# A change to a kernel

A Trainium2 kernel in Tile for eight cores. Each change is traced through the code before it is run; then its result is given, and at the end why.

## The inputs

From the reference program:

~~~python
kernel_name = 'mk_vit_tower_cls_d1_tok_img1024_r4_4debcc'
~~~

The reference program's inputs, by name, type and shape, before any split over the cores:

~~~text
x: bfloat16 [4, 1, 512, 256]
cls_tok: bfloat16 [1, 1, 256]
L0_tok_w_qkv: bfloat16 [768, 256]
L0_tok_b_qkv: bfloat16 [768]
L0_tok_w_out: bfloat16 [256, 256]
L0_tok_b_out: bfloat16 [256]
L0_attn_Wq: bfloat16 [256, 256]
L0_attn_Wk: bfloat16 [256, 256]
L0_attn_Wv: bfloat16 [256, 256]
L0_attn_Wo: bfloat16 [256, 256]
L0_attn_gn_weight: bfloat16 [256]
L0_attn_gn_bias: bfloat16 [256]
L0_ffn_U1: bfloat16 [256, 64]
L0_ffn_V1: bfloat16 [64, 1024]
L0_ffn_b1: bfloat16 [1024]
L0_ffn_U2: bfloat16 [1024, 64]
L0_ffn_V2: bfloat16 [64, 256]
L0_ffn_b2: bfloat16 [256]
~~~

## The kernel

This version passes the check below.

~~~python
import contextlib
import numpy as np
import ml_dtypes
from concourse import mybir
import concourse.bass as bass
AF = mybir.ActivationFunctionType
ALU = mybir.AluOpType
AX = mybir.AxisListType
BF = mybir.dt.bfloat16
F32 = mybir.dt.float32
GROUPS = [list(range(8))]
EPS = 1e-5
def input_shard_spec():
    return {"x": (("core_a", "core_b"), None, None, None)}
def _tables():
    g = 1.0 - np.exp(np.linspace(np.log(1.0 / 32.0), np.log(1.0 / 512.0), 8).astype(np.float32))
    g = g.astype(np.float32).astype(np.float64)
    p = np.arange(128)
    j = np.arange(1, 257)
    gf = np.stack([g[p // 32], g[4 + p // 32]], 1)
    gq = gf[:, :, None] ** j[None, None, :]
    gk = gf[:, :, None] ** (-j[None, None, :])
    gqk = np.stack([gq, gk], 2)
    gcol = np.repeat(g, 32)
    jt = 1 + p[:, None] + 128 * np.arange(2)[None, :]
    gkt = gcol[None, None, :] ** (-jt[:, :, None])
    gend = gf ** 256
    bones = np.kron(np.eye(4), np.ones((32, 32))) / (513.0 * 32.0)
    mean = np.full((128, 128), 1.0 / 256.0)
    f32 = np.concatenate([a.reshape(128, -1) for a in (gqk, gkt, gend, bones, mean)], 1).astype(np.float32)
    causal = (np.arange(128)[None, :] >= p[:, None]).astype(np.float32)
    bm = np.kron(np.eye(4), np.ones((32, 32)))
    b16 = np.concatenate([causal, bm], 1).astype(ml_dtypes.bfloat16)
    return f32, b16
def kernel(tc, ins, outs):
    nc = tc.nc
    out = outs[0]
    f32np, b16np = _tables()
    cf_d = nc.inline_tensor(f32np, name="cf32")
    cb_d = nc.inline_tensor(b16np, name="cb16")
    ET = mybir.EngineType
    with (
        tc.sbuf_pool(name="sb", bufs=1) as sb,
        tc.sbuf_pool(name="pp", bufs=12) as pp,
        tc.psum_pool(name="po", bufs=1) as po,
        tc.manual_schedule(engines={ET.PE, ET.Activation, ET.DVE, ET.SP}),
    ):
        warm = sb.tile([128, 512], BF, name="warm")
        nc.vector.memset(warm[:], 0.0)
        xT = sb.tile([128, 2, 512], BF, name="xT")
        w0 = sb.tile([128, 256], BF, name="w0")
        wrow = ins["L0_tok_w_qkv"].rearrange("(h c) d -> h c d", c=48)
        nc.sync.dma_start(out=w0[:], in_=wrow[0:4, 0:32])
        nc.sync.dma_start_transpose(out=xT[:], in_=ins["x"][0, 0])
        bq = sb.tile([1, 16, 32], BF, name="bq")
        bv = sb.tile([128, 16, 16], BF, name="bv")
        bsrc = ins["L0_tok_b_qkv"].rearrange("(o h c) -> o h c", o=1, c=48)
        nc.vector.memset(bq[:], 0.0)
        nc.scalar.dma_start(out=bq[:, :, 0:16], in_=bsrc[:, :, 0:16])
        nc.scalar.dma_start(out=bv[:], in_=bsrc[:, :, 32:48].broadcast_to((128, 16, 16)))
        wT = sb.tile([128, 96, 16], BF, name="wT")
        nc.sync.dma_start_transpose(out=wT[:], in_=wrow.rearrange("h c d -> h (c d)"))
        wqkv = wT[:].rearrange("p (c t) h -> p c t h", t=2)
        oT = sb.tile([128, 5, 2, 256], BF, name="oT")
        woutT, wkT, wvT, wqT, woT = [oT[:, i] for i in range(5)]
        for i, n in enumerate(["L0_tok_w_out", "L0_attn_Wk", "L0_attn_Wv", "L0_attn_Wq", "L0_attn_Wo"]):
            nc.sync.dma_start_transpose(out=oT[:, i], in_=ins[n][:, :])
        borow = sb.tile([1, 256], BF, name="borow")
        nc.sync.dma_start(out=borow[:], in_=ins["L0_tok_b_out"].rearrange("(o n) -> o n", o=1))
        clsT = sb.tile([128, 2], BF, name="clsT")
        nc.sync.dma_start(out=clsT[:], in_=ins["cls_tok"].rearrange("a b (t p) -> p (a b t)", p=128))
        cf = sb.tile([128, f32np.shape[1]], F32, name="cf")
        nc.sync.dma_start(out=cf[:], in_=cf_d[:, :])
        cb = sb.tile([128, 256], BF, name="cb")
        nc.sync.dma_start(out=cb[:], in_=cb_d[:, :])
        gnw = sb.tile([128, 2, 2], BF, name="gnw")
        nc.sync.dma_start(out=gnw[:, :, 0], in_=ins["L0_attn_gn_weight"].rearrange("(t p) -> p t", p=128))
        nc.sync.dma_start(out=gnw[:, :, 1], in_=ins["L0_attn_gn_bias"].rearrange("(t p) -> p t", p=128))
        cls4 = sb.tile([4, 256], BF, name="cls4")
        nc.sync.dma_start(out=cls4[:], in_=ins["cls_tok"][0].broadcast_to((4, 256)))
        u1 = sb.tile([128, 2, 64], BF, name="u1")
        nc.sync.dma_start(out=u1[:], in_=ins["L0_ffn_U1"].rearrange("(t p) r -> p t r", p=128))
        v1 = sb.tile([65, 1024], BF, name="v1")
        nc.sync.dma_start(out=v1[0:64], in_=ins["L0_ffn_V1"][:, :])
        nc.sync.dma_start(out=v1[64:65], in_=ins["L0_ffn_b1"].rearrange("(o n) -> o n", o=1))
        u2 = sb.tile([128, 8, 64], BF, name="u2")
        nc.sync.dma_start(out=u2[:], in_=ins["L0_ffn_U2"].rearrange("(t p) r -> p t r", p=128))
        v2 = sb.tile([65, 256], BF, name="v2")
        nc.sync.dma_start(out=v2[0:64], in_=ins["L0_ffn_V2"][:, :])
        nc.sync.dma_start(out=v2[64:65], in_=ins["L0_ffn_b2"].rearrange("(o n) -> o n", o=1))
        gqk = cf[:, 0:1024].rearrange("p (g s j) -> p g s j", g=2, s=2)
        gkt = cf[:, 1024:1536].rearrange("p (t j) -> p t j", t=2)
        gend = cf[:, 1536:1538]
        bones = cf[:, 1538:1666]
        mones = cf[:, 1666:1794]
        causal = cb[:, 0:128]
        bmask = cb[:, 128:256].rearrange("p (i e) -> p i e", i=4)
        idn_t = sb.tile([128, 128], BF, name="idn")
        nc.gpsimd.memset(idn_t[:], 0.0)
        nc.gpsimd.affine_select(
            out=idn_t[:], in_=idn_t[:], compare_op=ALU.not_equal, fill=1.0, base=0, pattern=[[-1, 128]], channel_multiplier=1
        )
        idn = idn_t[:]
        ones = sb.tile([1, 256], BF, name="ones")
        nc.vector.memset(ones[:], 1.0)
        wqk0 = sb.tile([128, 2, 144], BF, name="wqk0")
        nc.vector.memset(wqk0[:, :, 128:144], 0.0)
        tiny = sb.tile([1, 4], F32, name="tiny")
        nc.vector.memset(tiny[:], 0.0)
        epst = sb.tile([128, 1], F32, name="epst")
        nc.vector.memset(epst[:], EPS)
        pidv = nc.vector.partition_id()
        qm = sb.tile([128, 1], F32, name="qm")
        nc.vector.tensor_reduce(out=qm[:], in_=idn.rearrange("p (i s c) -> p s i c", s=2, c=16)[:, 0], op=ALU.add, axis=AX.XY)
        nhalf = sb.tile([128, 8], F32, name="nhalf")
        nc.gpsimd.memset(nhalf[:], -0.5)
        vaug = sb.tile([128, 4, 16, 17], BF, name="vaug")
        nc.gpsimd.memset(vaug[:, :, :, 16:17], 1.0)
        st = sb.tile([128, 17, 2, 32], BF, name="st")
        nc.gpsimd.memset(st[:, 0:1], 0.0)
        pT = sb.tile([65, 260], BF, name="pT")
        qT2 = sb.tile([65, 260], BF, name="qT2")
        nc.gpsimd.memset(pT[64:65], 1.0)
        nc.gpsimd.memset(qT2[64:65], 1.0)
        y0s = sb.tile([128, 8, 2, 2], F32, name="y0s")
        nc.gpsimd.memset(y0s[:], 0.0)
        nc.scalar.activation(tiny[:, 0:1], epst[0:1], AF.Exp)
        xo = sb.tile([128, 2, 256], BF, name="xo")
        qT = sb.tile([128, 4, 256], BF, name="qT")
        kT = sb.tile([128, 4, 512], BF, name="kT")
        woS = sb.tile([128, 2, 256], BF, name="woS")
        gnb = sb.tile([128, 2, 128], BF, name="gnb")
        on = sb.tile([128, 2, 256], BF, name="on")
        rec = sb.tile([128, 2, 16], F32, name="rec")
        kv0 = sb.tile([1, 2, 256], BF, name="kv0")
        y0 = sb.tile([128, 2], F32, name="y0")
        pools = {}
        att = contextlib.ExitStack()
        pools["X"] = att.enter_context(tc.psum_pool(name="px", bufs=1))
        pools["S"] = att.enter_context(tc.psum_pool(name="ps", bufs=3))
        def D(shape, dt=F32):
            return pools["S"].tile(shape, dt, name="S", tag="S")
        def X(shape, dt=F32):
            return pools["X"].tile(shape, dt, name="X", tag="X")
        ob = po.tile([128, 512], F32, name="ob")
        o_ps = ob[:, 0:272].rearrange("p (h c) -> p h c", c=17)
        cols_seen = [0.0]
        def mm(o, lhsT, rhs, **kw):
            n = 1
            for d in rhs.shape[1:]:
                n *= d
            cols_seen[0] += n * rhs.shape[0] / 128 * (0.25 if o.shape[0] == 32 else 1)
            nc.tensor.matmul(o, lhsT=lhsT, rhs=rhs, **kw)
        def tr(o, src, ident):
            cols_seen[0] += ident.shape[-1] * src.shape[0] / 128
            nc.tensor.transpose(o, src, ident)
        def fill(n, dst=None):
            dst = pools["F"] if dst is None else dst
            for _ in range(n):
                nc.tensor.matmul(dst, lhsT=warm[:, 0:128], rhs=warm[:, 0:256], start=True, stop=True, skip_group_check=True)
        def k_proj(g):
            t = X([128, 512])
            for dt in range(2):
                if g == 0:
                    mm(t[:], lhsT=wqk0[:, dt, 16:144], rhs=xT[:, dt], start=dt == 0, stop=dt == 1)
                else:
                    for i in range(4):
                        mm(
                            t[32 * i : 32 * i + 32], lhsT=wqkv[:, 16:48, dt, 4 * g + i], rhs=xT[:, dt], start=dt == 0, stop=dt == 1, skip_group_check=True
                        )
            if g == 0:
                nc.scalar.copy(kT[:, g], t[:])
            else:
                nc.vector.tensor_copy(kT[:, g], t[:])
        bqc = sb.tile([128, 4], F32, name="bqc")
        def q_bias():
            bp = D([128, 4])
            for g in range(4):
                mm(
                    bp[:, g : g + 1], lhsT=bq[:, 4 * g : 4 * g + 4].rearrange("p h c -> p (h c)"), rhs=ones[:, 0:1], start=True, stop=True
                )
            nc.vector.tensor_copy(bqc[:], bp[:])
        def q_proj(g):
            t = ob[:, 0:256]
            for dt in range(2):
                if g == 0:
                    mm(t, lhsT=wqk0[:, dt, 0:128], rhs=xo[:, dt], start=dt == 0, stop=dt == 1)
                else:
                    for i in range(4):
                        mm(t[32 * i : 32 * i + 32], lhsT=wqkv[:, 0:32, dt, 4 * g + i], rhs=xo[:, dt], start=dt == 0, stop=dt == 1, skip_group_check=True)
            nc.vector.tensor_scalar(out=qT[:, g], in0=t, scalar1=bqc[:, g : g + 1], scalar2=qm[:], op0=ALU.add, op1=ALU.mult)
        def v_proj(t2):
            vp = (X([128, 512])[:] if t2 == 0 else ob[:]).rearrange("p (t c h) -> p t c h", t=2, c=16)
            for tt in range(2):
                t = 2 * t2 + tt
                for dt in range(2):
                    mm(vp[:, tt], lhsT=xT[:, dt, t * 128 : t * 128 + 128], rhs=wqkv[:, 32:48, dt], start=dt == 0, stop=dt == 1)
            nc.vector.tensor_tensor(
                out=vaug[:, 2 * t2 : 2 * t2 + 2, :, 0:16],
                in0=vp.rearrange("p t c h -> p t h c"),
                in1=bv[:, None].broadcast_to((128, 2, 16, 16)),
                op=ALU.add,
            )
        cT = sb.tile([128, 2], F32, name="cT")
        cmean = sb.tile([128, 1], F32, name="cmean")
        cx = sb.tile([128, 2], F32, name="cx")
        cx2 = sb.tile([128, 2], F32, name="cx2")
        cvar = sb.tile([128, 1], F32, name="cvar")
        crs = sb.tile([128, 1], F32, name="crs")
        cn = sb.tile([128, 2], BF, name="cn")
        q0 = sb.tile([128, 2], BF, name="q0")
        sce = sb.tile([128, 2, 32], F32, name="sce")
        scbd = sb.tile([128, 2, 4, 32], BF, name="scbd")
        def cls_a():
            nc.vector.tensor_copy(cT[:], clsT[:])
            cm = X([128, 2])[:]
            mm(cm, lhsT=mones, rhs=cT[:], start=True, stop=True)
            nc.vector.tensor_reduce(out=cmean[:], in_=cm, op=ALU.add, axis=AX.X)
            nc.vector.tensor_scalar(out=cx[:], in0=cT[:], scalar1=cmean[:], scalar2=None, op0=ALU.subtract)
            nc.vector.tensor_tensor(out=cx2[:], in0=cx[:], in1=cx[:], op=ALU.mult)
        def cls_b():
            cv = X([128, 2])[:]
            mm(cv, lhsT=mones, rhs=cx2[:], start=True, stop=True)
            nc.vector.tensor_reduce(out=cvar[:], in_=cv, op=ALU.add, axis=AX.X)
            nc.vector.tensor_scalar(out=cvar[:], in0=cvar[:], scalar1=EPS, scalar2=None, op0=ALU.add)
            nc.gpsimd.tensor_tensor(out=crs[:], in0=cvar[:], in1=nhalf[:, 0:1], op=ALU.pow)
            nc.gpsimd.tensor_scalar(out=cn[:], in0=cx[:], scalar1=crs[:], scalar2=None, op0=ALU.mult)
        def cls_c():
            c3 = X([128, 512])
            for i, w in enumerate([wkT, wvT]):
                for dt in range(2):
                    mm(c3[0:1, i * 256 : i * 256 + 256], lhsT=cn[:, dt : dt + 1], rhs=w[:, dt], start=dt == 0, stop=dt == 1)
            c4 = X([128, 2])[:]
            for g in range(2):
                for dt in range(2):
                    mm(c4[:, g : g + 1], lhsT=wqT[:, dt, g * 128 : g * 128 + 128], rhs=cn[:, dt : dt + 1], start=dt == 0, stop=dt == 1)
            nc.vector.tensor_copy(kv0[:].rearrange("p i d -> p (i d)"), c3[0:1])
            nc.vector.tensor_copy(q0[:], c4)
        def cls_d():
            sc_ps = X([128, 2, 32])[:]
            for g in range(2):
                for i in range(4):
                    c0 = (4 * g + i) * 32
                    mm(sc_ps[32 * i : 32 * i + 32, g], lhsT=kv0[:, 0, c0 : c0 + 32], rhs=kv0[:, 1, c0 : c0 + 32], start=True, stop=True)
            nc.vector.tensor_copy(st[:, 9], sc_ps)
            nc.gpsimd.tensor_tensor(out=sce[:], in0=st[:, 9], in1=gend[:, :, None].broadcast_to((128, 2, 32)), op=ALU.mult)
            nc.gpsimd.tensor_copy(st[:, 10:17], st[:, 9:10].broadcast_to((128, 7, 2, 32)))
            nc.gpsimd.tensor_tensor(
                out=scbd[:],
                in0=st[:, 9, :, None, :].broadcast_to((128, 2, 4, 32)),
                in1=bmask[:, None].broadcast_to((128, 2, 4, 32)),
                op=ALU.mult,
            )
        def cls_e():
            y0p = X([128, 2])[:]
            for g in range(2):
                mm(y0p[:, g : g + 1], lhsT=scbd[:, g].rearrange("p i e -> p (i e)"), rhs=q0[:, g : g + 1], start=True, stop=True)
            nc.vector.tensor_copy(y0[:], y0p)
            nc.gpsimd.tensor_copy(y0s[:, 0::2, :, 0], y0[:, None].broadcast_to((128, 4, 2)))
            nc.gpsimd.tensor_tensor(
                out=y0s[:, 0::2, :, 1], in0=y0[:, None].broadcast_to((128, 4, 2)), in1=y0[:, None].broadcast_to((128, 4, 2)), op=ALU.mult
            )
            for g in range(2):
                nc.gpsimd.tensor_scalar(out=woS[:, g], in0=woT[:, g], scalar1=gnw[:, g, 0:1], scalar2=None, op0=ALU.mult)
            nc.gpsimd.tensor_copy(gnb[:], gnw[:, :, 1:2].broadcast_to((128, 2, 128)))
        wm = D([128, 512])
        for _ in range(4):
            mm(wm[:], lhsT=warm[:, 0:128], rhs=warm[:], start=True, stop=True)
        wp = D([128, 2, 128], BF)
        for dt in range(2):
            tr(wp[:, dt], w0[:, dt * 128 : dt * 128 + 128], idn)
        nc.vector.tensor_copy(wqk0[:, :, 0:128], wp[:])
        for _ in range(3):
            mm(wm[:], lhsT=warm[:, 0:128], rhs=warm[:], start=True, stop=True)
        nc.vector.tensor_copy(xo[:], xT[:, :, bass.ds((pidv % 2) * 256, 256)])
        k_proj(0)
        q_bias()
        q_proj(0)
        P = {}
        def batch(b, target=0):
            qt, g = b // 4, b % 4
            s = [D([128, 2, 4, 128]) for _ in range(2)]
            if target:
                fill(max(0, int(np.ceil((target - cols_seen[0]) / 256.0))), s[0][:, 0, 0:2])
            cols_seen[0] = 0.0
            for kt in range(4):
                for i in range(4):
                    r = 32 * i
                    mm(
                        s[i // 2][:, i % 2, kt],
                        lhsT=kT[r : r + 32, g, kt * 128 : kt * 128 + 128],
                        rhs=qT[r : r + 32, g, qt * 128 : qt * 128 + 128],
                        start=True,
                        stop=True,
                    )
            for pr in range(2):
                t = pp.tile([128, 2, 4, 128], BF, name="P", tag="P")
                nc.scalar.activation(t[:], s[pr][:], AF.Exp, scale=0.25)
                P[2 * b + pr] = t
        def av(j):
            p = j % 8
            for a in range(2):
                h = 2 * p + a
                for kt in range(4):
                    mm(o_ps[:, h], lhsT=P[j][:, a, kt], rhs=vaug[:, kt, h], start=kt == 0, stop=kt == 3, skip_group_check=True)
        def normalize(qt, h0, h1):
            nc.vector.reciprocal(out=rec[:, qt, h0:h1], in_=o_ps[:, h0:h1, 16])
            nc.vector.tensor_tensor(
                out=on[:, qt].rearrange("p (h c) -> p h c", c=16)[:, h0:h1],
                in0=o_ps[:, h0:h1, 0:16],
                in1=rec[:, qt, h0:h1, None].broadcast_to((128, h1 - h0, 16)),
                op=ALU.mult,
            )
        hbh = sb.tile([128, 2, 256], BF, name="hbh")
        hbl = sb.tile([128, 2, 256], BF, name="hbl")
        hn = sb.tile([128, 2, 256], BF, name="hn")
        onT = sb.tile([128, 2, 256], BF, name="onT")
        hnT = sb.tile([128, 2, 256], BF, name="hnT")
        kt_sb = sb.tile([128, 2, 256], BF, name="kt_sb")
        v_sb = sb.tile([128, 2, 256], BF, name="v_sb")
        qd = sb.tile([128, 2, 2, 256], BF, name="qd")
        A = sb.tile([128, 8, 3, 128], BF, name="A")
        def rstd(var, nm, np_=128, act=False):
            rs = sb.tile([np_, 1], F32, name="rs" + nm)
            if act:
                nc.scalar.activation(rs[:], var, AF.Abs_reciprocal_sqrt, bias=epst[0:np_])
            else:
                nc.gpsimd.tensor_scalar(out=rs[:], in0=var, scalar1=EPS, scalar2=None, op0=ALU.add)
                nc.gpsimd.tensor_tensor(out=rs[:], in0=rs[:], in1=nhalf[0:np_, 0:1], op=ALU.pow)
            return rs
        def stats(src, nm, np_=128):
            st6 = sb.tile([np_, 6], F32, name="st6" + nm)
            nc.vector.bn_stats(out=st6[:], in_=src)
            mv = sb.tile([np_, 2], F32, name="mv" + nm)
            nc.vector.bn_aggr(out=mv[:], in_=st6[:])
            return mv
        def both(dst, src, fast):
            if fast:
                nc.scalar.copy(dst[:, 0], src[:, 0])
                nc.vector.tensor_copy(dst[:, 1], src[:, 1])
            else:
                nc.vector.tensor_copy(dst, src)
        def half_a(qt):
            c = slice(qt * 128, qt * 128 + 128)
            tp = X([128, 2, 128], BF)
            for et in range(2):
                tr(tp[:, et], on[:, qt, et * 128 : et * 128 + 128], idn)
            both(onT[:, :, c], tp[:], qt == 1)
        def half_b0(qt):
            hp = X([128, 256])
            mm(hp[:], lhsT=ones[:, 0:128], rhs=borow[:], start=True, stop=False)
            return hp
        def half_b(qt, hp):
            c = slice(qt * 128, qt * 128 + 128)
            for et in range(2):
                mm(hp[:], lhsT=onT[:, et, c], rhs=woutT[:, et], start=False, stop=et == 1)
            mv = stats(hp[:], f"a{qt}")
            rs = rstd(mv[:, 1:2], f"a{qt}", act=qt == 1)
            if qt == 0:
                nc.vector.tensor_copy(hbh[:, qt], hp[:])
            nc.vector.tensor_scalar(out=hn[:, qt], in0=hp[:], scalar1=mv[:, 0:1], scalar2=rs[:], op0=ALU.subtract, op1=ALU.mult)
            if qt == 1:
                nc.scalar.copy(hbh[:, qt], hp[:])
            nc.vector.tensor_tensor(out=hbl[:, qt], in0=hp[:], in1=hbh[:, qt], op=ALU.subtract)
        def half_c(qt):
            c = slice(qt * 128, qt * 128 + 128)
            tp = X([128, 2, 128], BF)
            for dt in range(2):
                tr(tp[:, dt], hn[:, qt, dt * 128 : dt * 128 + 128], idn)
            both(hnT[:, :, c], tp[:], qt == 1)
        def half_kv(qt):
            c = slice(qt * 128, qt * 128 + 128)
            if qt == 0:
                kvp = X([128, 2, 256])
                kp, vp = kvp[:, 0], kvp[:, 1]
            else:
                kp, vp = X([128, 256])[:], X([128, 256])[:]
            for dt in range(2):
                mm(kp, lhsT=hnT[:, dt, c], rhs=wkT[:, dt], start=dt == 0, stop=dt == 1)
            for dt in range(2):
                mm(vp, lhsT=hnT[:, dt, c], rhs=wvT[:, dt], start=dt == 0, stop=dt == 1)
            nc.vector.tensor_tensor(out=kt_sb[:, qt], in0=kp, in1=gkt[:, qt], op=ALU.mult)
            if qt == 1:
                nc.scalar.copy(v_sb[:, qt], vp)
            else:
                nc.vector.tensor_copy(v_sb[:, qt], vp)
        def half_qk(qt, g):
            c = slice(qt * 128, qt * 128 + 128)
            qp = X([128, 2, 128])
            for i, w in enumerate([wqT, wkT]):
                for dt in range(2):
                    mm(qp[:, i], lhsT=w[:, dt, g * 128 : g * 128 + 128], rhs=hnT[:, dt, c], start=dt == 0, stop=dt == 1)
            nc.vector.tensor_tensor(out=qd[:, g, :, c], in0=qp[:], in1=gqk[:, g, :, c], op=ALU.mult)
        def a00(i):
            s = X([128, 2, 128])
            r = slice(32 * i, 32 * i + 32)
            for g in range(2):
                mm(s[:, g], lhsT=qd[r, g, 1, 0:128], rhs=qd[r, g, 0, 0:128], start=True, stop=True)
            nc.vector.tensor_tensor(out=A[:, i : i + 5 : 4, 0], in0=s[:], in1=causal[:, None].broadcast_to((128, 2, 128)), op=ALU.mult)
        def kq(g):
            k_proj(g)
            q_proj(g)
        k_proj(1)
        batch(0)
        q_proj(1)
        batch(1, 1800)
        k_proj(2)
        q_proj(2)
        batch(2, 2500)
        k_proj(3)
        q_proj(3)
        batch(3, 2500)
        v_proj(0)
        v_proj(1)
        batch(4, 3000)
        cls_a()
        for j in range(4):
            av(j)
        cls_b()
        batch(5, 1900)
        for j in range(4, 8):
            av(j)
        normalize(0, 0, 16)
        cls_c()
        batch(6, 1900)
        cls_d()
        av(8)
        half_a(0)
        av(9)
        hp = half_b0(0)
        half_b(0, hp)
        batch(7, 1900)
        av(10)
        av(11)
        pools["F"] = D([128, 512])[:, 0:256]
        fill(2)
        half_c(0)
        fill(3)
        half_kv(0)
        av(12)
        av(13)
        fill(2)
        half_qk(0, 0)
        half_qk(0, 1)
        av(14)
        normalize(1, 0, 14)
        fill(2)
        av(15)
        cls_e()
        nc.scalar.activation(tiny[:, 1:2], P[15][0:1, 0, 0, 0:1], AF.Abs_reciprocal_sqrt)
        normalize(1, 14, 16)
        fill(2)
        att.close()
        tail = contextlib.ExitStack()
        pools["X"] = tail.enter_context(tc.psum_pool(name="px2", bufs=3, reuse_waits="tile"))
        pools["S"] = tail.enter_context(tc.psum_pool(name="ps2", bufs=2, reuse_waits="tile"))
        pools["F"] = ob[:, 256:512]
        hp = half_b0(1)
        half_a(1)
        fill(2)
        half_b(1, hp)
        a00(0)
        fill(6)
        half_c(1)
        a00(1)
        fill(2)
        half_kv(1)
        a00(2)
        half_qk(1, 0)
        se = X([128, 2, 32])
        for g in range(2):
            for t in range(2):
                for i in range(4):
                    c0 = (4 * g + i) * 32
                    mm(
                        se[32 * i : 32 * i + 32, g],
                        lhsT=kt_sb[:, t, c0 : c0 + 32],
                        rhs=v_sb[:, t, c0 : c0 + 32],
                        start=g == 0 and t == 0,
                        stop=t == 1,
                        skip_group_check=True,
                    )
        se_sb = sb.tile([128, 2, 32], BF, name="se_sb")
        for g in range(2):
            nc.vector.scalar_tensor_tensor(out=se_sb[:, g], in0=se[:, g], scalar=gend[:, g : g + 1], in1=sce[:, g], op0=ALU.mult, op1=ALU.add)
        rs_all = sb.tile([128, 8, 4], F32, name="rs_all")
        with tc.collective(replica_groups=GROUPS, shared_outs=[st[:, 1:9], rs_all[:]], sems=2) as cc:
            inc = cc.remote_dma_broadcast_einops(st[:, 1:9], se_sb[:], remote_sem=cc.sems[0], repeat="R p g e -> S p R g e")
            half_qk(1, 1)
            a00(3)
            for j in range(2):
                s = D([128, 2, 2, 2, 128])
                for g in range(2):
                    for kt in range(2):
                        for a in range(2):
                            r = slice(32 * (2 * j + a), 32 * (2 * j + a) + 32)
                            mm(
                                s[:, a, g, kt], lhsT=qd[r, g, 1, kt * 128 : kt * 128 + 128], rhs=qd[r, g, 0, 128:256], start=True, stop=True
                            )
                Av = A[:].rearrange("p (g j a) t q -> p j a g t q", g=2, j=2)[:, j]
                nc.vector.tensor_tensor(
                    out=Av[:, :, :, 2], in0=s[:, :, :, 1], in1=causal[:, None, None].broadcast_to((128, 2, 2, 128)), op=ALU.mult
                )
                nc.scalar.copy(Av[:, :, :, 1], s[:, :, :, 0])
            fill(4)
            cc.wait_inc(cc.sems[0], inc, acquire=[st[:, 1:9]])
            s0c = sb.tile([128, 2, 32], BF, name="s0c")
            s0bd = sb.tile([128, 2, 4, 32], BF, name="s0bd")
            idx = pidv + 9 - (pidv % 2) * 9
            nc.vector.tensor_copy(s0c[:], st[:].rearrange("p s g e -> p (s g e)")[:, bass.ds(idx * 64, 64)].rearrange("p (g e) -> p g e", g=2))
            nc.vector.tensor_tensor(
                out=s0bd[:],
                in0=s0c[:, :, None, :].broadcast_to((128, 2, 4, 32)),
                in1=bmask[:, None].broadcast_to((128, 2, 4, 32)),
                op=ALU.mult,
            )
            stat = sb.tile([128, 2, 2], F32, name="stat")
            junk = sb.tile([128, 256], BF, name="junk")
            yp = X([128, 2, 256])
            for g in range(2):
                for i in range(4):
                    h = 4 * g + i
                    o_ = yp[32 * i : 32 * i + 32, g]
                    mm(o_, lhsT=v_sb[:, 0, h * 32 : h * 32 + 32], rhs=A[:, h, 0:2], start=g == 0, stop=False, skip_group_check=True)
                    mm(o_[:, 128:256], lhsT=v_sb[:, 1, h * 32 : h * 32 + 32], rhs=A[:, h, 2], start=False, stop=False, skip_group_check=True)
            for g in range(2):
                mm(yp[:, g], lhsT=s0bd[:, g].rearrange("p i e -> p (i e)"), rhs=qd[:, g, 0], start=False, stop=True, skip_group_check=True)
            for g in range(2):
                nc.scalar.activation(junk[:], yp[:, g], AF.Square, accum_out=stat[:, g, 1:2])
            nc.vector.tensor_reduce(out=stat[:, :, 0:1], in_=yp[:], op=ALU.add, axis=AX.X)
            inc = cc.remote_dma_broadcast_einops(rs_all[:], stat[:].rearrange("p g s -> p (g s)"), remote_sem=cc.sems[1], repeat="R p c -> S p R c")
            yb = sb.tile([128, 2, 256], BF, name="yb")
            nc.vector.tensor_copy(yb[:, 0], yp[:, 0])
            nc.scalar.copy(yb[:, 1], yp[:, 1])
            h2 = D([128, 2, 512])[:, :, 0:256]
            gbank = D([128, 8, 128])
            for qt in range(2):
                mm(h2[:, qt], lhsT=idn, rhs=hbh[:, qt], start=True, stop=False, skip_group_check=True)
                mm(h2[:, qt], lhsT=idn, rhs=hbl[:, qt], start=False, stop=False, skip_group_check=True)
                for g in range(2):
                    mm(h2[:, qt], lhsT=gnb[:, g], rhs=woT[:, g], start=False, stop=False, skip_group_check=True)
            gp = X([128, 8, 2, 2])
            mm(gp[:].rearrange("p r g s -> p (r g s)"), lhsT=bones, rhs=y0s[:].rearrange("p r g s -> p (r g s)"), start=True, stop=False)
            fill(8)
            cc.wait_inc(cc.sems[1], inc, acquire=[rs_all[:]])
        mm(gp[:].rearrange("p r g s -> p (r g s)"), lhsT=bones, rhs=rs_all[:].rearrange("p r c -> p (r c)"), start=False, stop=True)
        gs = sb.tile([128, 2, 2], F32, name="gs")
        off = (pidv // 2) * 8
        gpf = gp[:].rearrange("p r g s -> p (r g s)")
        gpair = sb.tile([128, 4, 2, 2], F32, name="gpair")
        gp0 = sb.tile([128, 4, 2, 2], F32, name="gp0")
        nc.vector.tensor_copy(gp0[:], gp[:, 0::2])
        nc.vector.tensor_tensor(out=gpair[:], in0=gp[:, 1::2], in1=gp0[:], op=ALU.add)
        nc.vector.tensor_copy(gs[:].rearrange("p g s -> p (g s)"), gpair[:].rearrange("p b g s -> p (b g s)")[:, bass.ds((pidv // 2) * 4, 4)])
        gv = sb.tile([128, 2], F32, name="gv")
        nc.vector.tensor_tensor(out=gv[:], in0=gs[:, :, 0], in1=gs[:, :, 0], op=ALU.mult)
        nc.vector.tensor_tensor(out=gv[:], in0=gs[:, :, 1], in1=gv[:], op=ALU.subtract)
        gr = sb.tile([128, 2], F32, name="gr")
        nc.scalar.activation(gr[:], gv[:], AF.Abs_reciprocal_sqrt, bias=epst[:])
        yn = sb.tile([128, 2, 256], BF, name="yn")
        for g in range(2):
            nc.vector.tensor_scalar(out=yn[:, g], in0=yb[:, g], scalar1=gs[:, g, 0:1], scalar2=gr[:, g : g + 1], op0=ALU.subtract, op1=ALU.mult)
        gvc = sb.tile([128, 4, 2], F32, name="gvc")
        nc.gpsimd.tensor_tensor(out=gvc[:], in0=gpair[:, :, :, 0], in1=gpair[:, :, :, 0], op=ALU.mult)
        nc.gpsimd.tensor_tensor(out=gvc[:], in0=gpair[:, :, :, 1], in1=gvc[:], op=ALU.subtract)
        nc.gpsimd.tensor_scalar(out=gvc[:], in0=gvc[:], scalar1=EPS, scalar2=None, op0=ALU.add)
        grc = sb.tile([128, 4, 2], F32, name="grc")
        nc.gpsimd.tensor_tensor(out=grc[:], in0=gvc[:], in1=nhalf[:].rearrange("p (b g) -> p b g", g=2), op=ALU.pow)
        yc = sb.tile([128, 2, 4], BF, name="yc")
        yd = sb.tile([128, 4, 2], F32, name="yd")
        nc.gpsimd.tensor_tensor(out=yd[:], in0=y0[:, None].broadcast_to((128, 4, 2)), in1=gpair[:, :, :, 0], op=ALU.subtract)
        nc.gpsimd.tensor_tensor(out=yc[:].rearrange("p g b -> p b g"), in0=yd[:], in1=grc[:], op=ALU.mult)
        hn2 = sb.tile([128, 2, 256], BF, name="hn2")
        hT2 = sb.tile([128, 2, 260], BF, name="hT2")
        G = sb.tile([128, 8, 256], BF, name="G")
        fo = [sb.tile([128, 256], BF, name=f"fo{q}") for q in range(2)]
        allo = [sb.tile([128, 8, 256], BF, name=f"allo{q}") for q in range(2)]
        cols = [slice(0, 128), slice(128, 256), slice(256, 260)]
        mvs = {}
        fill(10)
        for qt in range(2):
            for g in range(2):
                mm(h2[:, qt], lhsT=yn[:, g, cols[qt]], rhs=woS[:, g], start=False, stop=g == 1, skip_group_check=True)
        mvs[0] = stats(h2[:, 0], "b0")
        rs0 = rstd(mvs[0][:, 1:2], "b0", act=True)
        mvs[1] = stats(h2[:, 1], "b1")
        rs1 = rstd(mvs[1][:, 1:2], "b1", act=True)
        nc.scalar.activation(tiny[:, 2:3], rs1[0:1], AF.Gelu_apprx_tanh)
        for qt, rs in enumerate([rs0, rs1]):
            nc.vector.tensor_scalar(out=hn2[:, qt], in0=h2[:, qt], scalar1=mvs[qt][:, 0:1], scalar2=rs[:], op0=ALU.subtract, op1=ALU.mult)
        def tr2(qt):
            tp = X([128, 2, 128], BF)
            for dt in range(2):
                tr(tp[:, dt], hn2[:, qt, dt * 128 : dt * 128 + 128], idn)
            nc.vector.tensor_copy(hT2[:, :, cols[qt]], tp[:])
        def f_u1(qt, n=128):
            fp = X([64, n])
            for dt in range(2):
                mm(fp[:], lhsT=u1[:, dt], rhs=hT2[:, dt, cols[qt]], start=dt == 0, stop=dt == 1)
            nc.vector.tensor_copy(pT[0:64, cols[qt]], fp[:])
        def f_v1(qt):
            gp_ = gbank
            for f in range(8):
                mm(gp_[:, f], lhsT=v1[:, f * 128 : f * 128 + 128], rhs=pT[:, cols[qt]], start=True, stop=True)
            for f in range(0, 8, 4):
                nc.scalar.activation(G[:, f : f + 4, cols[qt]], gp_[:, f : f + 4], AF.Gelu_apprx_tanh)
        def f_u2(qt, n=128):
            q2 = X([64, n])
            for f in range(8):
                mm(q2[:], lhsT=u2[:, f], rhs=G[:, f, cols[qt]] if n == 128 else Gc[:, f], start=f == 0, stop=f == 7)
            nc.vector.tensor_copy(qT2[0:64, cols[qt]], q2[:])
        def f_v2(qt):
            mm(h2[:, qt], lhsT=qT2[:, cols[qt]], rhs=v2[:], start=False, stop=True, skip_group_check=True)
            nc.vector.tensor_copy(fo[qt][:], h2[:, qt])
        hnc = sb.tile([4, 256], BF, name="hnc")
        Gc = sb.tile([128, 8, 4], BF, name="Gc")
        foc = sb.tile([4, 256], BF, name="foc")
        h2c = ob[0:4, 0:256]
        def c_wo():
            mm(h2c, lhsT=idn[0:4, 0:4], rhs=cls4[:], start=True, stop=False, skip_group_check=True)
            for g in range(2):
                mm(h2c, lhsT=gnb[:, g, 0:4], rhs=woT[:, g], start=False, stop=False, skip_group_check=True)
            for g in range(2):
                mm(h2c, lhsT=yc[:, g], rhs=woS[:, g], start=False, stop=g == 1, skip_group_check=True)
        crow = {}
        def c_st():
            mv = stats(h2c, "c", 4)
            rs = rstd(mv[:, 1:2], "c", 4)
            nc.gpsimd.tensor_scalar(out=mv[:, 0:1], in0=mv[:, 0:1], scalar1=rs[:], scalar2=None, op0=ALU.mult)
            crow["ln"] = (mv, rs)
        def c_ln():
            mv, rs = crow["ln"]
            nc.vector.tensor_scalar(out=hnc[:], in0=h2c, scalar1=rs[:], scalar2=mv[:, 0:1], op0=ALU.mult, op1=ALU.subtract)
        def c_tr():
            tp = X([128, 2, 4], BF)
            for dt in range(2):
                tr(tp[:, dt], hnc[:, dt * 128 : dt * 128 + 128], idn[0:4, 0:4])
            nc.vector.tensor_copy(hT2[:, :, 256:260], tp[:])
        def c_v1():
            gc = X([128, 8, 4])
            for f in range(8):
                mm(gc[:, f], lhsT=v1[:, f * 128 : f * 128 + 128], rhs=pT[:, 256:260], start=True, stop=True)
            nc.scalar.activation(Gc[:], gc[:], AF.Gelu_apprx_tanh)
        def c_v2():
            mm(h2c, lhsT=qT2[:, 256:260], rhs=v2[:], start=False, stop=True, skip_group_check=True)
            nc.vector.tensor_copy(foc[:], h2c)
        c_wo()
        fill(6)
        tr2(0)
        tr2(1)
        f_u1(0)
        c_st()
        f_v1(0)
        f_u1(1)
        f_v1(1)
        c_ln()
        f_u2(0)
        with tc.collective(replica_groups=GROUPS, shared_outs=[allo[0][:], allo[1][:]], sems=2) as cc:
            f_v2(0)
            inc = cc.remote_dma_broadcast_einops(allo[0][:], fo[0][:], remote_sem=cc.sems[0], repeat="R p d -> S p R d")
            f_u2(1)
            f_v2(1)
            cc.remote_dma_broadcast_einops(allo[1][:], fo[1][:], remote_sem=cc.sems[1], repeat="R p d -> S p R d")
            c_tr()
            f_u1(2, 4)
            c_v1()
            f_u2(2, 4)
            c_v2()
            for qt in range(2):
                cc.wait_inc(cc.sems[qt], inc, acquire=[allo[qt][:]])
        for qt in range(2):
            for b in range(4):
                eng = [nc.sync, nc.scalar][b % 2]
                dst = out[b, 1:513].rearrange("(c t p) d -> t p c d", c=2, t=2)[qt]
                eng.dma_start(out=dst, in_=allo[qt][:, 2 * b : 2 * b + 2])
            if qt == 0:
                nc.sync.dma_start(out=out[:, 0, :], in_=foc[:])
        tail.close()
~~~

## The check

Each version is built for the chip and then run in the instruction-level simulator with its race detector on. The run must end, and the outputs must be finite and agree with the reference within bounds. A version can fail by a data race, a semaphore race, a deadlock, NaN or inf, wrong values, a read of memory that it has not written, or a refusal by the build. The simulator fills memory that was never written with NaN and refuses most reads of bytes that still belong to an earlier tile. Tile gives a tile its slot at its first write; tiles of one tag take their slots in the order in which the code first writes them, while other ready work may be reordered; a deadlock over slots is found when the kernel is built.

## Change 1, to the kernel above

~~~diff
--- before.py
+++ after.py
@@ -39,6 +39,7 @@
     cf_d = nc.inline_tensor(f32np, name="cf32")
     cb_d = nc.inline_tensor(b16np, name="cb16")
     ET = mybir.EngineType
+    LO, HI = 1e-30, 1e25
     with (
         tc.sbuf_pool(name="sb", bufs=1) as sb,
         tc.sbuf_pool(name="pp", bufs=12) as pp,
@@ -320,8 +321,13 @@
         v_sb = sb.tile([128, 2, 256], BF, name="v_sb")
         qd = sb.tile([128, 2, 2, 256], BF, name="qd")
         A = sb.tile([128, 8, 3, 128], BF, name="A")
+        named = {}
+        def sm(shape, nm):
+            if nm not in named:
+                named[nm] = sb.tile(shape, F32, name=nm)
+            return named[nm]
         def rstd(var, nm, np_=128, act=False):
-            rs = sb.tile([np_, 1], F32, name="rs" + nm)
+            rs = sm([np_, 1], "rs" + nm)
             if act:
                 nc.scalar.activation(rs[:], var, AF.Abs_reciprocal_sqrt, bias=epst[0:np_])
             else:
@@ -329,9 +335,9 @@
                 nc.gpsimd.tensor_tensor(out=rs[:], in0=rs[:], in1=nhalf[0:np_, 0:1], op=ALU.pow)
             return rs
         def stats(src, nm, np_=128):
-            st6 = sb.tile([np_, 6], F32, name="st6" + nm)
+            st6 = sm([np_, 6], "st6" + nm)
             nc.vector.bn_stats(out=st6[:], in_=src)
-            mv = sb.tile([np_, 2], F32, name="mv" + nm)
+            mv = sm([np_, 2], "mv" + nm)
             nc.vector.bn_aggr(out=mv[:], in_=st6[:])
             return mv
         def both(dst, src, fast):
@@ -350,12 +356,12 @@
             hp = X([128, 256])
             mm(hp[:], lhsT=ones[:, 0:128], rhs=borow[:], start=True, stop=False)
             return hp
-        def half_b(qt, hp):
+        def half_b(qt, hp, act=False):
             c = slice(qt * 128, qt * 128 + 128)
             for et in range(2):
                 mm(hp[:], lhsT=onT[:, et, c], rhs=woutT[:, et], start=False, stop=et == 1)
             mv = stats(hp[:], f"a{qt}")
-            rs = rstd(mv[:, 1:2], f"a{qt}", act=qt == 1)
+            rs = rstd(mv[:, 1:2], f"a{qt}", act=act or qt == 1)
             if qt == 0:
                 nc.vector.tensor_copy(hbh[:, qt], hp[:])
             nc.vector.tensor_scalar(out=hn[:, qt], in0=hp[:], scalar1=mv[:, 0:1], scalar2=rs[:], op0=ALU.subtract, op1=ALU.mult)
@@ -397,6 +403,36 @@
             for g in range(2):
                 mm(s[:, g], lhsT=qd[r, g, 1, 0:128], rhs=qd[r, g, 0, 0:128], start=True, stop=True)
             nc.vector.tensor_tensor(out=A[:, i : i + 5 : 4, 0], in0=s[:], in1=causal[:, None].broadcast_to((128, 2, 128)), op=ALU.mult)
+        okt = sb.tile([128, 32], F32, name="okt")
+        okc = sb.tile([128, 32], BF, name="okc")
+        flag = sb.tile([1, 1], mybir.dt.int32, name="flag")
+        onec = sb.tile([128, 1], BF, name="onec")
+        nc.gpsimd.memset(onec[:], 1.0)
+        def in_range():
+            rf = rec[:].rearrange("p q h -> p (q h)")
+            nc.vector.tensor_scalar(out=okt[:], in0=rf, scalar1=LO, scalar2=None, op0=ALU.is_ge)
+            nc.vector.scalar_tensor_tensor(out=okc[:], in0=rf, scalar=HI, in1=okt[:], op0=ALU.is_le, op1=ALU.mult)
+            n_ok = X([1, 32])
+            mm(n_ok[:], lhsT=onec[:], rhs=okc[:], start=True, stop=True)
+            nc.vector.tensor_reduce(out=flag[:], in_=n_ok[:], op=ALU.add, axis=AX.X)
+        nmax = sb.tile([128, 32], F32, name="nmax")
+        pq = sb.tile([128, 2, 512], BF, name="pq")
+        pk = sb.tile([128, 2, 4, 128], BF, name="pk")
+        def guarded(qt):
+            for h in range(16):
+                g, r, c = h // 4, slice(32 * (h % 4), 32 * (h % 4) + 32), qt * 16 + h
+                s = X([128, 512])
+                mm(s[:], lhsT=qT[r, g, qt * 128 : qt * 128 + 128], rhs=kT[r, g], start=True, stop=True)
+                nc.vector.tensor_reduce(out=nmax[:, c : c + 1], in_=s[:], op=ALU.max, axis=AX.X)
+                nc.vector.tensor_scalar(out=nmax[:, c : c + 1], in0=nmax[:, c : c + 1], scalar1=-0.25, scalar2=None, op0=ALU.mult)
+                nc.scalar.activation(pq[:, h % 2], s[:], AF.Exp, bias=nmax[:, c : c + 1], scale=0.25)
+                t = X([128, 4, 128], BF)
+                for kt in range(4):
+                    tr(t[:, kt], pq[:, h % 2, kt * 128 : kt * 128 + 128], idn)
+                nc.vector.tensor_copy(pk[:, h % 2], t[:])
+                for kt in range(4):
+                    mm(o_ps[:, h], lhsT=pk[:, h % 2, kt], rhs=vaug[:, kt, h], start=kt == 0, stop=kt == 3, skip_group_check=True)
+            normalize(qt, 0, 16)
         def kq(g):
             k_proj(g)
             q_proj(g)
@@ -459,6 +495,7 @@
         half_a(1)
         fill(2)
         half_b(1, hp)
+        in_range()
         a00(0)
         fill(6)
         half_c(1)
@@ -467,22 +504,40 @@
         half_kv(1)
         a00(2)
         half_qk(1, 0)
-        se = X([128, 2, 32])
-        for g in range(2):
-            for t in range(2):
-                for i in range(4):
-                    c0 = (4 * g + i) * 32
-                    mm(
-                        se[32 * i : 32 * i + 32, g],
-                        lhsT=kt_sb[:, t, c0 : c0 + 32],
-                        rhs=v_sb[:, t, c0 : c0 + 32],
-                        start=g == 0 and t == 0,
-                        stop=t == 1,
-                        skip_group_check=True,
-                    )
         se_sb = sb.tile([128, 2, 32], BF, name="se_sb")
-        for g in range(2):
-            nc.vector.scalar_tensor_tensor(out=se_sb[:, g], in0=se[:, g], scalar=gend[:, g : g + 1], in1=sce[:, g], op0=ALU.mult, op1=ALU.add)
+        def end_state():
+            se = X([128, 2, 32])
+            for g in range(2):
+                for t in range(2):
+                    for i in range(4):
+                        c0 = (4 * g + i) * 32
+                        mm(
+                            se[32 * i : 32 * i + 32, g],
+                            lhsT=kt_sb[:, t, c0 : c0 + 32],
+                            rhs=v_sb[:, t, c0 : c0 + 32],
+                            start=g == 0 and t == 0,
+                            stop=t == 1,
+                            skip_group_check=True,
+                        )
+            for g in range(2):
+                nc.vector.scalar_tensor_tensor(out=se_sb[:, g], in0=se[:, g], scalar=gend[:, g : g + 1], in1=sce[:, g], op0=ALU.mult, op1=ALU.add)
+        end_state()
+        n_ok = nc.values_load(flag[0:1, 0:1], engines=(ET.PE, ET.Activation, ET.DVE), min_val=0, max_val=4096)
+        with tc.If(n_ok < 4096):
+            for qt in range(2):
+                guarded(qt)
+            for qt in range(2):
+                half_a(qt)
+                hp = half_b0(qt)
+                half_b(qt, hp, True)
+                half_c(qt)
+                half_kv(qt)
+            half_qk(0, 0)
+            half_qk(0, 1)
+            half_qk(1, 0)
+            for i in range(3):
+                a00(i)
+            end_state()
         rs_all = sb.tile([128, 8, 4], F32, name="rs_all")
         with tc.collective(replica_groups=GROUPS, shared_outs=[st[:, 1:9], rs_all[:]], sems=2) as cc:
             inc = cc.remote_dma_broadcast_einops(st[:, 1:9], se_sb[:], remote_sem=cc.sems[0], repeat="R p g e -> S p R g e")
~~~

### Trace

1. Inventory of the diff.
 - `LO, HI = 1e-30, 1e25`: Python constants.
 - `named`/`sm`: tiles `rs*`, `st6*`, `mv*` are created once per name and returned again later.
 - `half_b(qt, hp, act=False)`: can force the ScalarE form of `rstd`.
 - `okt`, `okc`, `flag`, `onec` and `in_range()`: one X tile `[1, 32]`, with an int32 result in `flag`.
 - `nmax`, `pq`, `pk` and `guarded(qt)`: X tiles `[128,512]` F32 and `[128,4,128]` BF, with output to `o_ps`.
 - `in_range()` is called after `half_b(1, hp)`.
 - The `se` block becomes `end_state()`, called once outside the branch.
 - `values_load` of `flag` on PE, ACT and DVE, then `tc.If(n_ok < 4096)` repeating attention, both halves, `qd`, `A` and `se_sb`.

2. The cached tiles. Does any caller now share a buffer that used to be separate? The names are `a0`, `a1`, `b0`, `b1`, `c`, each with prefix `rs`, `st6` or `mv`. Outside the branch each is requested once, so the sharing is only between `half_b(0)`/`half_b(1)` and their repeats inside the branch. Both originals run first, so shapes `[128,1]`, `[128,6]` and `[128,2]` match. The repeat writes `st6a0` before `bn_aggr` reads it, and Tile tracks the write against earlier readers. The `c` names keep shape `[4,...]`.

3. Who writes `rec` before `in_range`? `normalize(0, 0, 16)` fills columns 0..15 of row 0. `normalize(1, 0, 14)` and `normalize(1, 14, 16)` fill row 1. All three precede `half_a(1)`, so the 32 columns of `rf` are written, with no NaN left over.

4. The arithmetic of the flag. `okt` is 1 where the value is at least 1e-30. `okc` is `(rf <= 1e25) * okt`, which is 0 or 1 and exact in BF. The matmul has lhsT `[128,1]` and rhs `[128,32]`, giving `[1,32]` with each element 128. The reduction gives 32 × 128 = 4096, exact in fp32, then stored as int32 4. bytes wide. `onec` is set by GpSimd in SBUF. The threshold `n_ok < 4096` and `max_val=4096` agree with the count. For ordinary scores a sum over 512 exponentials is of the order of hundreds, so `rec` is around 1e-3, inside the range, and the branch is not taken.

5. Is the int32 reduction a low-precision accumulation that the build refuses? The output is 4-byte, the input is fp32 PSUM, and the output goes to SBUF. The Trainium skill's VectorE page says compute is FP32 internally and exact for integers below 2^24. A 4-byte integer output does not narrow the sum as a BF one would. A small residual doubt about the builder's dtype list remains, with no printed line against it.

6. PSUM slots in the tail. `px2` has 3 slots of one bank, since the largest X tile is 512 × 4 = 2048 bytes. `ps2` has 2 slots of two banks, since 1024 × 4 = 4096 bytes. With `ob` that is 3 + 4 + 1 = 8 banks, unchanged. The `t` tile is 512 × 2 = 1024 bytes.

7. Can the new X tile deadlock? Order in the tail: `hp` slot 0, `tp` of `half_a(1)` slot 1, `n_ok` slot 2, `a00(0)` slot 1 once the copies into `onT` have read `tp`. PE runs half_b's matmuls, then the `n_ok` matmul, which waits for `okc`. DVE issues `hbl`, `okt`, `okc`, and then the reduction that waits for that matmul. No DVE instruction ahead of `okc` needs a PE instruction behind the `n_ok` matmul. The cycle does not exist. Inside the branch, at most `hp` plus one or two other X tiles are live.

8. Which engines does the branch body use, given a value loaded only on PE, ACT and DVE? `guarded` uses matmul, transpose, `nc.vector` and `nc.scalar.activation`. `half_b(qt, hp, True)` makes `rstd` take the `nc.scalar.activation` arm for qt 0 too, so its two `nc.gpsimd` lines are not traced. `half_a`, `half_c`, `half_kv`, `half_qk`, `a00` and `end_state` use only PE, DVE and ACT. No GpSimd, DMA or SP instruction lies in the branch, so the three engines suffice.

9. The accumulation inside `guarded`. `ob` columns h·17 to h·17+16 receive four matmuls, kt 0 with start and kt 3 with stop. Between them PE issues nothing else, so no other `first_mm` in that bank clears bits mid-group. This holds for h = 0, 7 and 15. The scores and transposes land in X banks. Fills touch `ob[:, 256:512]`, but none is in the branch. `normalize(qt, 0, 16)` follows all 16 heads, and the `guarded(1)` writes into the same bank wait for its reads through Tile's bank tracking. Operand shapes hold: qT `[32,128]` and kT `[32,512]` start at the same partition 32·(h % 4).

10. Does the repeat rebuild everything the later code reads? Attention, `on`, `onT`, `hbh`, `hbl`, `hnT`, `kt_sb`, `v_sb`, `qd` for (0,0), (0,1), (1,0), then `A` slot 0 for i = 0..2 and `se_sb`. The remaining `half_qk(1, 1)` and `a00(3)` come after the branch and read the newest `hnT` and `qd`. Softmax with bias −0.25·max is the same ratio. Both paths are consistent, and in the skipped case all these already hold first-pass values.

11. Is slot reuse ordered past the skipped branch? The X tile of `half_qk(1, 1)` may inherit a slot last used inside the branch. `flag` is produced before `se` is read, so loading `flag` alone does not order that DVE read before the new PE write. The branch is one scheduled unit, and Tile generates every semaphore and tracks accessors on both sides. The lines that emit those waits are not printed, so this cannot be turned into a race.

12. Does the `end_state` function alter the sums? `se` uses the same start rule, `g == 0 and t == 0`, which clears the bank once per quadrant. Group g = 1 then finds clear bits and overwrites. `se_sb` is written before the broadcast reads it. The new SBUF is about 4.5 KiB per partition, small beside the pool.

13. Weighing. No certain fault turned up: all inputs of the test are written, the count is exact, the branch stays on engines that hold the value, and slots suffice. The riskiest new access is PSUM slot reuse across the untaken branch, closed as far as the printed code goes by `with tc.If(n_ok < 4096)` being a tracked unit. The int32 reduction is second. The forecast is a pass.

Verdict before the run: it passes the check (chance of passing: 70 in 100).

### Result

The version was refused by the build.

~~~text
ValueError: Not accumulating in float32! This might be a precision bug. Fix or silence `with nc.allow_low_precision(reason=...):`
~~~

## Trying a fix

The message says that an instruction accumulates into something other than float32. In `in_range()`, `nc.vector.tensor_reduce(out=flag[:], in_=n_ok[:], op=ALU.add, axis=AX.X)` adds 32 columns of the float32 PSUM tile, while `flag` is declared `mybir.dt.int32`. Change 1 brought in both lines. Step 5 of the trace weighed this and let it pass because the output is 4 bytes wide, but the message asks for float32 itself. The sum is at most 32 × 128 = 4096, so no precision is at stake, yet the output type of an add-reduction is what counts. A repair must sum into a float32 tile and convert to int32 afterwards by a plain copy, since `values_load` needs the integer. The other printed add-reductions, into `qm`, `cmean`, `cvar` and `stat`, already write F32, and the one into `nmax` is a max into F32.

~~~diff
--- before.py
+++ after.py
@@ -407,4 +407,5 @@
         okc = sb.tile([128, 32], BF, name="okc")
         flag = sb.tile([1, 1], mybir.dt.int32, name="flag")
+        flagf = sb.tile([1, 1], F32, name="flagf")
         onec = sb.tile([128, 1], BF, name="onec")
         nc.gpsimd.memset(onec[:], 1.0)
@@ -415,5 +416,6 @@
             n_ok = X([1, 32])
             mm(n_ok[:], lhsT=onec[:], rhs=okc[:], start=True, stop=True)
-            nc.vector.tensor_reduce(out=flag[:], in_=n_ok[:], op=ALU.add, axis=AX.X)
+            nc.vector.tensor_reduce(out=flagf[:], in_=n_ok[:], op=ALU.add, axis=AX.X)
+            nc.vector.tensor_copy(flag[:], flagf[:])
         nmax = sb.tile([128, 32], F32, name="nmax")
         pq = sb.tile([128, 2, 512], BF, name="pq")
~~~

The reduction now writes float32, and the copy only converts one whole number, 4096, which float32 holds exactly. The cost is one SBUF tile of 4 bytes of data and one VectorE instruction ordered behind the reduction; no PSUM slot is added. The refusal stopped the build early, so a fault in the branch, in `values_load` or in the slots of the tail may still be hidden behind it. That is the main risk. Chance of passing: 72 in 100.

The patched version passed the check.

The pass confirms that an F32 sum followed by a separate conversion is accepted; the patched version was not run on a chip. The patch cures the fault for the check: `flagf` takes the sum, `flag` still feeds `values_load`, and nothing of the change is given up. By step 4 the branch is likely not taken on the test's inputs, so the pass shows that its body builds, not that its values are right. No other place needs mending. The F32 sum is one repair and not, as "must" in the try has it, the only one: the message also offers `nc.allow_low_precision(reason=...)`, which was not tried here. By the count of step 4 no precision was at stake, so the patch meets the builder's precaution rather than correcting a value.

## Why change 1 failed

The deciding rule is the builder's own and is stated in its message: an add reduction has to deliver its sum in float32, unless the refusal is silenced with `nc.allow_low_precision(reason=...)`. The test is on the declared output dtype, not on the size of the sum. Before the change no line met it, because the kernel had no integer tile and each of its add reductions wrote an F32 one.

On a chip. The build refuses this version, so no program exists and nothing reaches a chip.

The trace in hindsight. Step 5 went wrong. It asked the right question, whether the int32 reduction is a low-precision accumulation that the build refuses, then closed it with "A 4-byte integer output does not narrow the sum as a BF one would." That judged numerical safety, and "no printed line against it" closed the step on the absence of a rule. The printed code showed the odd one out: `flag` alone among the outputs of add reductions is `mybir.dt.int32`.

Step 13 ranked this reduction second, behind the PSUM slot reuse of step 11. The patched version keeps that branch and that reuse, and passed the check. Steps 4 and 6 recount correctly: 32 × 128 = 4096 and 3 + 4 + 1 = 8 banks.

To carry over. When a change adds an add reduction, read the declared dtype of its output tile: unless it is silenced with `nc.allow_low_precision(reason=...)`, the builder refuses an output that is not float32, such as the int32 `flag`, even where the sum is an exact small integer. Summing into an F32 tile and converting with a separate copy is accepted.
